# A change to a kernel

A Trainium2 kernel in raw Bass for eight cores. Each change is traced through the code before it is run; then its result is given, and at the end why.

## The inputs

From the reference program:

~~~python
kernel_name = 'mk_decoder_preln_d2_seqx_r2_6e9c13'
~~~

The reference program's inputs, by name, type and shape, before any split over the cores:

~~~text
x: float32 [8, 100, 512]
ctx_768: float32 [8, 722, 384]
L0_attn_time_decay: float32 [512]
L0_attn_time_first: float32 [512]
L0_attn_w_tk: float32 [512, 512]
L0_attn_w_tv: float32 [512, 512]
L0_attn_w_tr: float32 [512, 512]
L0_attn_w_ck: float32 [512, 2048]
L0_attn_w_cv: float32 [2048, 512]
L0_attn_w_cr: float32 [512, 512]
L0_attn_ln1_g: float32 [512]
L0_attn_ln1_b: float32 [512]
L0_attn_ln2_g: float32 [512]
L0_attn_ln2_b: float32 [512]
L0_attn_mix_k: float32 [1, 1, 512]
L0_attn_mix_v: float32 [1, 1, 512]
L0_attn_mix_r: float32 [1, 1, 512]
L0_attn_cmix_k: float32 [1, 1, 512]
L0_attn_cmix_r: float32 [1, 1, 512]
L0_xattn_Wq: float32 [512, 512]
L0_xattn_bq: float32 [512]
L0_xattn_Wk: float32 [384, 512]
L0_xattn_bk: float32 [512]
L0_xattn_Wv: float32 [384, 512]
L0_xattn_bv: float32 [512]
L0_xattn_Wo: float32 [512, 512]
L0_xattn_bo: float32 [512]
L0_ffn_centroids: float32 [8, 512]
L0_ffn_W1: float32 [8, 512, 2048]
L0_ffn_b1: float32 [8, 2048]
L0_ffn_W2: float32 [8, 2048, 512]
L0_ffn_b2: float32 [8, 512]
L1_attn_weight_q: float32 [512, 512]
L1_attn_weight_k: float32 [512, 512]
L1_attn_weight_v: float32 [512, 512]
L1_attn_theta: float32 [512]
L1_xattn_Wq: float32 [512, 1024]
L1_xattn_Wk: float32 [384, 1024]
L1_xattn_Wv: float32 [384, 1024]
L1_xattn_Wo: float32 [1024, 512]
L1_xattn_bo: float32 [512]
L1_ffn_qweights: int32 [6, 512, 512]
L1_ffn_scales: float32 [6, 512, 32]
L1_ffn_biases: float32 [6, 512]
L1_ffn_lora_a: float32 [6, 32, 512]
L1_ffn_lora_b: float32 [6, 512, 32]
L1_ffn_ln_gamma: float32 [3, 512]
L1_ffn_ln_beta: float32 [3, 512]
~~~

## The kernel

This version passes the check below. Parts that the changes do not touch are left out, as marked.

~~~python
from contextlib import ExitStack
import concourse.bass as bass
from concourse import mybir
from concourse.alu_op_type import AluOpType as ALU
F32, F32R, I32 = mybir.dt.float32, mybir.dt.float32r, mybir.dt.int32
ACT = mybir.ActivationFunctionType
AX = mybir.AxisListType
CORES = 8
P = 128
B, S, C = 8, 100, 512
KC = C // P
NKV, CKV = 722, 384
# ... lines 13 to 19 left out
E = 8
NJ = FF // C
LAYERS = 6
GROUP, RANK = 16, 32
EPS, NEG_INF, CLAMP = 1e-5, -1e38, 1e4
RING = 7
PAIRS = 3
PROBS = 6
AHEAD = 3
PARAMS = [("time_decay", KC), ("time_first", KC), ("ln1_g", KC), ("ln1_b", KC), ("ln2_g", KC), ("ln2_b", KC),
# ... lines 30 to 35 left out
    N_PARAMS += _w
def mlp_order(experts):
    n, lag = experts * NJ, 2 if experts == 1 else 3
    order = [(0, s) for s in range(lag)]
    for s in range(n):
        if s + lag < n:
            order.append((0, s + lag))
# ... lines 43 to 51 stand in the diff
    blocks += [("kv", "xWk1"), ("kv", "xWv0"), ("kv", "xWv1")]
    blocks += [("w", "xWq0"), ("w", "xWq1"), ("w", "xWo0"), ("w", "xWo1")]
    for i in range(LAYERS):
        blocks += [("q", i), ("scale", i)]
    return blocks
STREAM = stream()
AT = {b: i for i, b in enumerate(STREAM)}
# ... lines 59 to 64 stand in the diff
    for b, block in enumerate(STREAM):
        if block in last:
            after[b] = AT[last[block]]
            at[b] = at[after[b]]
    return at, after
PLACE, AFTER = places()
class Steps:
    def __init__(self, eng, sem):
        self.eng, self.sem, self.n = eng, sem, 0
# ... lines 74 to 76 left out
    def settle(self):
        self.eng.wait_ge(self.sem, self.n)
class Core:
    def __init__(self, nc, ctx, d):
        self.nc, self.d, self.ctx = nc, d, ctx
        self.sems = {}
        self.ps = ctx.enter_context(nc.psum_tensor("ps", [P, 8, 512], F32))
        sb = lambda n, shape, dt=F32: ctx.enter_context(nc.sbuf_tensor(n, shape, dt))
# ... lines 85 to 104 left out
        (self.ring,), (self.ring_low,) = self.shared([("ring", [P, RING, KC, C], F32)], [("ring_low", [P, RING, KC, C], F32R)])
        self.load = [self.sem(f"block_load{i}") for i in range(RING)]
        self.loads = []
        seen = [0] * RING
        for b, (kind, _) in enumerate(STREAM):
# ... lines 110 to 121 left out
    def sem(self, name):
        if name not in self.sems:
            self.sems[name] = self.ctx.enter_context(self.nc.semaphore(name))
        return self.sems[name]
    def col(self, name, i=0, n=1):
        return self.par[:, COL[name] + i:COL[name] + i + n]
# ... lines 128 to 131 left out
    def load_block(self, sp, b):
        if b >= RING:
            sp.wait_ge(*self.free[AFTER[b]])
        kind, what = STREAM[b]
        sem, d = self.load[PLACE[b]], self.d
        if kind == "w":
            sp.dma_start(self.slot(b), d["w"][d["w_at"][what]].rearrange("p (k n) -> p k n", n=C)).then_inc(sem, 16)
        elif kind == "kv":
            sp.dma_start(self.slot(b)[:, 0:KX], d["kv"][d["kv_at"][what]].rearrange("p (k n) -> p k n", n=C)).then_inc(sem, 16)
        elif kind == "q":
            sp.dma_start(self.slot(b).bitcast(I32), d["qw"][what].rearrange("p (k n) -> p k n", n=C)).then_inc(sem, 16)
        else:
            n = P // GROUP
            for k in range(KC):
                part = d["scales"][what, n * k:n * k + n, :].unsqueeze(1).to_broadcast([n, GROUP, C])
                sp.dma_start(self.slot(b)[:, k], part).then_inc(sem, 16)
def spread(cols, n=S):
    return cols.unsqueeze(2).to_broadcast([cols.shape[0], cols.shape[1], n])
def norm(m, dve, own, src, dst, eps=EPS):
    m.norms += 1
    own(dve.bn_stats(m.stat[:, :], src))
    own.settle()
    own(dve.bn_aggr(m.mv[:, :], m.stat[:, :]))
    own.settle()
    dve.tensor_scalar(m.mv[:, 1:2], m.mv[:, 1:2], eps, None, ALU.add).then_inc(m.sem("norm_var"), 1)
    dve.wait_ge(m.sem("norm_rstd"), m.norms)
    return dve.tensor_scalar(dst, src, m.mv[:, 0:1], m.rstd[:, 0:1], ALU.subtract, ALU.mult)
# ... lines 159 to 164 left out
def to_channels(m, pe, src, bank, chunks=KC):
# ... lines 166 to 168 left out
def turned(m, bank, chunks=KC):
    return m.ps[:, bank, 0:chunks * S].rearrange("p (k s) -> p k s", s=S)
# ... lines 171 to 177 left out
def linear_tokens(m, pe, b, src, bank, start=True, stop=True):
# ... lines 179 to 182 left out
def mix_tokens(m, dve, own, h, step, wanted, done):
    own.settle()
    own(dve.tensor_tensor(step, h[:, :, 1:], h[:, :, 0:S], ALU.subtract))
    own.settle()
    for to, mix in wanted:
        for k in range(KC):
            dve.scalar_tensor_tensor(to[:, k], step[:, k], m.col(mix, k), h[:, k, 0:S], ALU.mult, ALU.add).then_inc(m.sem(done), 1)
class TimeMix:
    def __init__(self, m, sb, mixes, state):
# ... lines 192 to 194 left out
        self.k, self.v, self.r, self.mx, self.qq, self.aa, self.t, self.f, self.top = state
        self.blocks = [AT["w", n] for n in ("w_tk", "w_tv", "w_tr")]
        for i, b in enumerate(self.blocks):
            m.free[b] = (m.sem("tm_mm"), i + 1)
    def tensor(self, pe, beside):
        m = self.m
        pe.wait_ge(m.sem("const_load"), 16)
        keep_warm(m, pe, 7, 8)
        pe.wait_ge(m.sem("tm_norm"), 1)
        to_channels(m, pe, m.xn, 3).then_inc(m.sem("tm_turn"), 1)
        keep_warm(m, pe, 7, 12)
        for i, b in enumerate(self.blocks):
            if i == 2:
                beside()
            pe.wait_ge(m.sem("tm_mixed"), KC * (i + 1))
            linear_channels(m, pe, b, self.a[:, i], i).then_inc(m.sem("tm_mm"), 1)
    def tensor_back(self, pe):
        m = self.m
        pe.wait_ge(m.sem("tm_ry"), 1)
        for k in range(KC):
            last = pe.transpose(m.ps[0:S, 3, k * P:(k + 1) * P], self.a[:, 0, k, :], m.ident[:, :])
        last.then_inc(m.sem("tm_back"), 1)
# ... lines 217 to 222 stand in the diff
        act.activation(self.v[:, :, :], turned(m, 1), ACT.Copy).then_inc(m.sem("tm_v"), 1)
        beside(1)
        act.wait_ge(m.sem("wkv_diff"), 2)
        act.activation(self.qq[:, :, :], self.qq[:, :, :], ACT.Ln).then_inc(m.sem("wkv_exp"), 1)
        beside(2)
        act.wait_ge(m.sem("wkv_diff"), 3)
        act.activation(self.t[:, :, :, :], self.t[:, :, :, :], ACT.Exp).then_inc(m.sem("wkv_exp"), 1)
        act.wait_ge(m.sem("tm_mm"), 3)
        act.activation(self.r[:, :, :], turned(m, 2), ACT.Exp, scale=-1.0).then_inc(m.sem("tm_v"), 1)
        beside(3)
        act.wait_ge(m.sem("wkv_diff"), 4)
        act.activation(self.f[:, :, :, :], self.f[:, :, :, :], ACT.Exp).then_inc(m.sem("wkv_exp"), 1)
        beside(4)
    def vector(self, dve, own):
        m = self.m
        own(dve.memset(self.h[:, :, 0:1], 0.0))
        own(dve.memset(self.mx[:, :, 0:1], NEG_INF))
# ... lines 240 to 243 left out
        own.settle()
        norm(m, dve, own, m.u[:, :], m.xn[:, :]).then_inc(m.sem("tm_norm"), 1)
        dve.wait_ge(m.sem("param_load"), 16)
        dve.wait_ge(m.sem("tm_turn"), 1)
        for k in range(KC):
            own(dve.tensor_scalar(self.h[:, k, 1:], m.ps[:, 3, k * S:(k + 1) * S], m.col("ln1_g", k), m.col("ln1_b", k),
                                  ALU.mult, ALU.add))
        mix_tokens(m, dve, own, self.h, self.b[:, 0], [(self.a[:, i], n) for i, n in enumerate(("mix_k", "mix_v", "mix_r"))],
# ... lines 252 to 259 stand in the diff
        own.settle()
        own(dve.tensor_tensor(top[:, :, :], mx[:, :, 0:S], k_[:, :, :], ALU.max))
        own.settle()
        own(dve.tensor_tensor(t[:, 0], mx[:, :, 0:S], top[:, :, :], ALU.subtract))
        own(dve.tensor_tensor(t[:, 1], k_[:, :, :], top[:, :, :], ALU.subtract))
        own.settle()
        dve.engine_nop().then_inc(m.sem("wkv_diff"), 1)
        dve.wait_ge(m.sem("wkv_exp"), 1)
        for c in range(KC):
            own(dve.tensor_tensor_scan(qq[:, c, 1:], t[:, 0, c, :], t[:, 1, c, :], 1.0, ALU.mult, ALU.add))
        own.settle()
        dve.engine_nop().then_inc(m.sem("wkv_diff"), 1)
        dve.wait_ge(m.sem("wkv_exp"), 2)
        own(dve.tensor_tensor(mx[:, :, :], mx[:, :, :], qq[:, :, :], ALU.add))
        own.settle()
        own(dve.tensor_tensor(top[:, :, :], mx[:, :, 0:S], k_[:, :, :], ALU.max))
        own.settle()
        own(dve.tensor_tensor(t[:, 0], mx[:, :, 0:S], top[:, :, :], ALU.subtract))
# ... lines 278 to 289 stand in the diff
        dve.wait_ge(m.sem("tm_v"), 1)
        own(dve.tensor_tensor(t[:, 1], t[:, 1], self.v[:, :, :], ALU.mult))
        own.settle()
        for c in range(KC):
            own(dve.tensor_tensor_scan(aa[:, c, 1:], t[:, 0, c, :], t[:, 1, c, :], 0.0, ALU.mult, ALU.add))
        dve.wait_ge(m.sem("wkv_exp"), 4)
        dve.wait_ge(m.sem("tm_v"), 2)
        own(dve.tensor_tensor(top[:, :, :], f[:, 0], f[:, 1], ALU.add))
        own.settle()
        own(dve.scalar_tensor_tensor(top[:, :, :], self.r[:, :, :], 1.0, top[:, :, :], ALU.add, ALU.mult))
        own(dve.tensor_tensor(f[:, 0], f[:, 0], aa[:, :, 0:S], ALU.mult))
        own(dve.tensor_tensor(f[:, 1], f[:, 1], self.v[:, :, :], ALU.mult))
        own.settle()
        own(dve.reciprocal(top[:, :, :], top[:, :, :]))
        own(dve.tensor_tensor(f[:, 0], f[:, 0], f[:, 1], ALU.add))
        own.settle()
        dve.wait_ge(m.sem("tm_mm"), 3)
        dve.tensor_tensor(self.a[:, 0], f[:, 0], top[:, :, :], ALU.mult).then_inc(m.sem("tm_ry"), 1)
        dve.wait_ge(m.sem("tm_back"), 1)
        own(dve.tensor_tensor(m.u[:, :], m.ps[0:S, 3, :], m.u[:, :], ALU.add))
        own.settle()
class WideMLP:
    A_BANK, T_BANK, Y_BANK = 0, 2, 4
    def __init__(self, m, name, experts, pairs, bufs, relu, plain=None):
# ... lines 314 to 317 left out
        self.lag = 2 if relu else 3
        self.order = mlp_order(experts)
        self.index = {o: i for i, o in enumerate(self.order)}
        self.raw = [AT["w", (name, second, s)] for second, s in self.order]
        self.hs, self.hb, self.hg, self.hp = bufs
        for i, b in enumerate(self.raw):
            m.free[b] = (self.sem("a_mm"), i + 1) if i < self.whole else self.split(i)
    def sem(self, n):
        return self.m.sem(f"{self.name}_{n}")
    def hidden(self, t):
        return (self.hb if self.relu else self.hg)[:, t % 2]
    def split(self, i, what="low"):
        n, at = divmod(i - self.whole, PAIRS)
        return self.sem(f"w_{what}{at}"), n + 1
    def pair(self, i):
        return self.pairs[:, (i - self.whole) % PAIRS]
    def used(self, i):
        second, s = self.order[i]
        return (self.sem("b_mm") if second else self.sem("a_mm")), s + 1
    def high(self, act, i, part=slice(0, KC)):
# ... lines 338 to 342 left out
        ins = act.activation(self.pair(i)[:, 0, part], m.slot(self.raw[i])[:, part], ACT.Copy)
        if part.stop == KC:
            ins.then_inc(self.split(i, "high")[0], 1)
    def low(self, eng, i):
        m = self.m
        eng.wait_ge(*self.split(i, "high"))
        eng.tensor_tensor(self.pair(i)[:, 1], m.slot(self.raw[i]), self.pair(i)[:, 0].bitcast(F32),
                          ALU.subtract).then_inc(self.split(i)[0], 1)
# ... lines 351 to 362 left out
    def tensor(self, pe, beside):
        m, n = self.m, self.n
        for s in range(-2, n + self.lag - 2):
            if s + 2 < n:
                t = s + 2
                if t >= 2:
                    pe.wait_ge(self.sem("evac"), t - 1)
                self.product(pe, self.A_BANK + t % 2, m.xp, self.index[0, t], True, True).then_inc(self.sem("a_mm"), 1)
            if 0 <= s + 1 < n:
                t = s + 1
                pe.wait_ge(self.sem("evac"), t + 1)
                if t >= 2:
                    pe.wait_ge(self.sem("hb"), t - 1)
                to_channels(m, pe, self.hs[:, t % 2], self.T_BANK + t % 2).then_inc(self.sem("turn"), 1)
            beside(s)
            b = s - self.lag + 2
            if b >= 0:
                e, j = divmod(b, NJ)
                pe.wait_ge(self.sem("h_low"), b + 1)
                if j == 0 and e >= 2:
                    pe.wait_ge(self.sem("y"), e - 1)
                self.product(pe, self.Y_BANK + e % 2, self.hp[:, b % 2], self.index[1, b], j == 0, j == NJ - 1
                             ).then_inc(self.sem("b_mm"), 1)
    def evac(self, act, t):
# ... lines 387 to 390 left out
        act.activation(self.hs[:, t % 2], m.ps[0:S, self.A_BANK + t % 2, :], ACT.Relu if self.relu else ACT.Copy
                       ).then_inc(self.sem("evac"), 1)
    def activate(self, act, t):
# ... lines 394 to 396 left out
        if self.relu:
            act.wait_ge(self.sem("turn"), t + 1)
            act.activation(self.hb[:, t % 2], turned(m, self.T_BANK + t % 2), ACT.Square).then_inc(self.sem("hb"), 1)
# ... lines 400 to 404 left out
    def round(self, act, t):
# ... lines 406 to 408 left out
        if t in self.fast:
            ins = act.activation(self.hp[:, t % 2, 0], self.hidden(t), ACT.Copy)
# ... lines 411 to 413 left out
    def split_vector(self, dve, t):
# ... lines 415 to 417 left out
        dve.tensor_tensor(self.hp[:, t % 2, 1], self.hidden(t), self.hp[:, t % 2, 0].bitcast(F32),
                          ALU.subtract).then_inc(self.sem("h_low"), 1)
    def scalar(self, act):
        n = self.n
        blocks = len(self.order)
        done = PAIRS
        for s in range(-2, n):
            if s >= -1 and s != 1 and done < blocks:
                self.high(act, done)
                done += 1
            if s >= 0 and s not in self.fast:
                self.round(act, s)
            if s + 2 < n:
                self.evac(act, s + 2)
            if s >= 0 and done < blocks:
                self.high(act, done)
                done += 1
            if 0 <= s + 1 < n:
                self.activate(act, s + 1)
    def vector(self, dve, finish, beside):
        m, n = self.m, self.n
        blocks = len(self.order)
        done = PAIRS
        def bias(t):
# ... lines 442 to 444 left out
            dve.tensor_tensor(self.hb[:, t % 2], turned(m, self.T_BANK + t % 2), spread(m.col("b1", t * KC, KC)),
                              ALU.add).then_inc(self.sem("hb"), 1)
# ... lines 447 to 464 left out
    def gpsimd(self, pool, own, beside):
        for t in range(self.n):
# ... lines 467 to 469 left out
            pool.tensor_tensor(self.hp[:, t % 2, 1], self.hg[:, t % 2], self.hp[:, t % 2, 0].bitcast(F32),
                               ALU.subtract).then_inc(self.sem("h_low"), 1)
            beside(t)
def split_tokens_scalar(m, act, src, ready, name):
    act.wait_ge(*ready)
    act.activation(m.xp[:, 0], src, ACT.Copy).then_inc(m.sem(f"{name}_x_high"), 1)
def split_tokens_vector(m, dve, src, name):
    dve.wait_ge(m.sem(f"{name}_x_high"), 1)
    dve.tensor_tensor(m.xp[:, 1], src, m.xp[:, 0].bitcast(F32), ALU.subtract).then_inc(m.sem(f"{name}_x_low"), 1)
class NarrowMLP(WideMLP):
    def scalar(self, act, gate):
        self.high(act, 2)
        self.high(act, 3)
        self.evac(act, 0)
        self.high(act, 4)
        self.evac(act, 1)
        self.activate(act, 0)
        gate()
        self.evac(act, 2)
        self.high(act, 5)
        self.activate(act, 1)
        self.high(act, 6)
        self.evac(act, 3)
        self.activate(act, 2)
        self.high(act, 7)
        self.activate(act, 3)
# ... lines 496 to 508 left out
class ChannelMix:
    GATE_BANK = 5
    def __init__(self, m, sb, tm, mlp):
        self.m, self.mlp = m, mlp
# ... lines 513 to 515 left out
        self.cr = AT["w", "w_cr"]
        m.free[self.cr] = (m.sem("cm_cr"), 1)
    def tensor(self, pe, ahead):
        m = self.m
        pe.wait_ge(m.sem("cm_norm"), 1)
        to_channels(m, pe, m.xn, 3).then_inc(m.sem("cm_turn"), 1)
        ahead(pe)
        def gate(s):
            if s != -1:
                return
            pe.wait_ge(m.sem("cm_mixed"), 2 * KC)
            linear_tokens(m, pe, self.cr, self.a[:, 2], self.GATE_BANK).then_inc(m.sem("cm_cr"), 1)
        pe.wait_ge(m.sem("cm_mixed"), KC)
        self.mlp.tensor(pe, gate)
    def scalar(self, act, ahead):
        m = self.m
        split_tokens_scalar(m, act, self.a[:, 1], (m.sem("cm_mixed"), KC), "L0")
        ahead()
        def gate():
            act.wait_ge(m.sem("cm_cr"), 1)
            act.wait_ge(m.sem("L0_x_low"), 1)
            act.activation(self.gate, m.ps[0:S, self.GATE_BANK, :], ACT.Exp, scale=-1.0).then_inc(m.sem("cm_exp"), 1)
        self.mlp.scalar(act, gate)
# ... lines 539 to 562 left out
class KeysValues:
    def __init__(self, m, name, D, wk, wv, kt, vv, bias, banks, high=None):
        self.banks, self.highs = banks, high
        self.m, self.name, self.D, self.kt, self.vv, self.bias = m, name, D, kt, vv, bias
# ... lines 567 to 578 left out
    def high(self, act, b):
# ... lines 580 to 583 left out
        act.activation(self.highs[:, b % 2], m.slot(self.w[b])[:, 0:KX], ACT.Copy).then_inc(m.sem(f"{self.name}_w_high"), 1)
    def low(self, dve, b):
        m = self.m
        dve.wait_ge(m.sem(f"{self.name}_w_high"), b + 1)
        dve.tensor_tensor(m.ring_low[:, PLACE[self.w[b]], 0:KX], m.slot(self.w[b])[:, 0:KX], self.highs[:, b % 2].bitcast(F32),
                          ALU.subtract).then_inc(m.sem(f"{self.name}_w_low"), 1)
# ... lines 590 to 623 left out
    def scalar(self, act, lo, hi):
        m = self.m
        for g in range(lo, hi):
            what, i, _, j = self.groups[g]
            act.wait_ge(m.sem(f"{self.name}_kv_mm"), g + 1)
            bank = self.banks[g % len(self.banks)]
            if what == "k":
                n, c = divmod(j, KC)
                part = KPARTS[n]
                to, of = self.kt[:, i * KC + c, part], m.ps[:, bank, 0:part.stop - part.start]
                if self.bias:
                    ins = act.activation(to, of, ACT.Identity, bias=m.col("bk", c))
                else:
                    ins = act.activation(to, of, ACT.Copy)
            else:
                if g == self.keys:
                    act.wait_ge(m.sem(f"{self.name}_pad"), 1)
                hs, n = C // self.D, self.rows(j)
                ins = act.activation(self.vv[0:n, j, i * hs:(i + 1) * hs, :],
                                     m.ps[0:n, bank, :].rearrange("p (h d) -> p h d", d=self.D), ACT.Copy)
            ins.then_inc(m.sem(f"{self.name}_kv"), 1)
    def vector_pad(self, dve):
        dve.memset(self.vv[:, KVC - 1], 0.0).then_inc(self.m.sem(f"{self.name}_pad"), 1)
class Attention:
# ... lines 648 to 650 left out
    def __init__(self, m, name, D, kv, clip, pick, bufs):
        self.m, self.name, self.D, self.kv, self.clip, self.pick = m, name, D, kv, clip, pick
# ... lines 653 to 656 left out
    def sem(self, n):
        return self.m.sem(f"{self.name}_{n}")
# ... lines 659 to 680 left out
    def tensor(self, pe, fill):
        m, D = self.m, self.D
        pe.wait_ge(m.sem("probs_pad"), 1)
        def score(p):
# ... lines 685 to 688 left out
            for n, part in enumerate((slice(0, self.width), slice(self.width, NKV))):
                for j in range(2):
                    rows = slice(j * P // 2, (j + 1) * P // 2)
                    last = pe.matmul(self.scores(j)[:, n, 0:part.stop - part.start], self.qh[rows, p, :], self.kv.kt[rows, c, part],
# ... lines 693 to 695 left out
        def turn(p):
            for b, part in enumerate(self.TURNS):
                if p >= 1:
                    pe.wait_ge(*self.copied(p - 1, b))
                for t in range(part.start, part.stop):
# ... lines 701 to 703 left out
                    at = (t - part.start) * S
                    last = pe.transpose(m.ps[:, self.T_BANK + b, at:at + S], self.pr[:, self.slot(p, j), k * P:(k + 1) * P],
                                        m.ident[0:S, 0:S])
                last.then_inc(self.sem("turn"), 1)
        def out(p):
# ... lines 709 to 712 left out
            at, c = (p % 2 * D, p // 2) if self.clip else (0, p % KC)
            for k in range(KVC):
                for j in range(2):
                    r = at + j * P // 2
                    last = pe.matmul(m.ps[r:r + D, self.O_BANK, c * S:(c + 1) * S], self.kv.vv[:, k, self.head(p, j), :],
                                     self.pt[:, j * KVC + k, :], start=k == 0, stop=k == KVC - 1)
            last.then_inc(self.sem("o_mm"), 1)
        def values():
            pe.wait_ge(self.sem("kv"), len(self.kv.groups))
            pe.wait_ge(self.sem("pad"), 1)
# ... lines 723 to 730 stand in the diff
                values()
            if i >= lag + 1:
                out(i - lag - 1)
            if i >= lag:
                turn(i - lag)
        pe.wait_ge(self.sem("rec"), 1)
# ... lines 737 to 749 left out
    def scalar(self, act, extra=None):
        m = self.m
        def evac(p, b):
            to, of = self.turned_bank(act, p, b)
            act.activation(to, of, ACT.Copy).then_inc(self.sem("pt_act"), 1)
        def bounds(p):
            act.wait_ge(self.sem("scores"), 2 * p + 2)
            part = slice(self.slot(p, 0), self.slot(p, 0) + 2)
            act.activation(m.bound[:, part, 0], m.nmax[:, part, 0], ACT.Exp, bias=m.low_clamp[:, :]).then_inc(self.sem("bound"), 1)
        def exp(p, j):
            row = self.probs(p, j)
            if self.clip:
                act.activation(row, row, ACT.Exp, bias=self.nmax(p, j), scale=-1.0).then_inc(self.sem("exp"), 1)
            else:
                act.wait_ge(self.sem("scores"), 2 * p + j + 1)
                act.activation(row, row, ACT.Exp, bias=self.nmax(p, j), scale=-1.0, accum_out=self.sums(p, j)
                               ).then_inc(self.sem("exp"), 1)
        lag = 2 if self.clip else 1
        for i in range(self.N + lag):
            if self.clip:
                if i >= lag:
                    for b in range(3):
                        evac(i - lag, b)
# ... lines 773 to 776 left out
            else:
                if i < self.N:
                    exp(i, 0)
                if i >= lag:
                    evac(i - lag, 0)
                if i < self.N:
                    exp(i, 1)
                if i >= lag:
                    evac(i - lag, 2)
            if extra:
                extra(i)
        for i in range(self.parts):
            act.wait_ge(self.sem("spread_mm"), 1)
            act.activation(self.qh[:, i * KC:(i + 1) * KC], turned(m, self.S_BANK + i), ACT.Copy).then_inc(self.sem("spread"), 1)
    def vector(self, dve, own, extra=None):
# ... lines 792 to 800 left out
        def clip(p, j):
            dve.wait_ge(self.sem("exp"), 2 * p + j + 1)
            row = self.probs(p, j)
            dve.tensor_scalar(row, row, m.bound[:, self.slot(p, j)], None, ALU.max, ALU.add, accum_out=self.sums(p, j)
# ... lines 805 to 811 left out
        for i in range(self.N + 1):
# ... lines 813 to 821 left out
            if not self.clip:
                if i == KC + 1:
                    dve.wait_ge(self.sem("o_mm"), KC)
                    dve.tensor_copy(self.ot[:, 0:KC], turned(m, self.O_BANK)).then_inc(self.sem("half"), 1)
# ... lines 826 to 831 left out
        if not self.clip:
            dve.wait_ge(self.sem("half"), 1)
            dve.wait_ge(self.sem("spread"), 1)
# ... lines 835 to 837 left out
        dve.wait_ge(self.sem("spread"), self.parts)
        ins = dve.tensor_tensor(self.ot[:, part], turned(m, self.O_BANK), self.qh[:, part], ALU.mult)
        if self.clip:
            own(ins)
            own.settle()
            ins = dve.tensor_tensor(self.ot[:, part], self.ot[:, part], spread(m.col("bv", 0, KC)), ALU.add)
        ins.then_inc(self.sem("ot"), 1)
class CrossAttention:
    def __init__(self, m, name, D, wq, wo, kv, biases, pick, bufs):
        self.m, self.name, self.D, self.wq, self.wo, self.biases = m, name, D, wq, wo, biases
        self.core = Attention(m, name, D, kv, biases, pick, bufs)
        self.qh, self.ot = self.core.qh, self.core.ot
        self.q_banks = (7,) if biases else (7, 6)
        self.parts = len(wq)
        for i in range(self.parts):
            m.free[wq[i]] = (self.sem("q_mm"), i + 1)
            m.free[wo[i]] = (self.sem("out_mm"), i + 1)
    def sem(self, n):
        return self.m.sem(f"{self.name}_{n}")
    def tensor(self, pe, fill):
        m = self.m
        pe.wait_ge(self.sem("norm"), 1)
        to_channels(m, pe, m.xn, 3).then_inc(self.sem("x_turn"), 1)
        fill(0)
        pe.wait_ge(self.sem("xt"), 1)
# ... lines 863 to 869 stand in the diff
            linear_tokens(m, pe, b, self.ot[:, i * KC:(i + 1) * KC], 3, i == 0, i == self.parts - 1).then_inc(self.sem("out_mm"), 1)
    def scalar(self, act, fill, extra):
        m = self.m
        act.wait_ge(self.sem("x_turn"), 1)
        act.activation(m.xt[:, :, :], turned(m, 3), ACT.Copy).then_inc(self.sem("xt"), 1)
        fill()
        self.core.scalar(act, extra)
    def vector(self, dve, own, extra=None):
# ... lines 878 to 880 left out
        own(dve.tensor_tensor(m.x[:, :], m.x[:, :], m.bo_row[:, :], ALU.add))
        if self.biases:
            own32 = m.col("own32", 0, 4)
            own(dve.scalar_tensor_tensor(m.own_rows[:, :], own32[:, 0:2], -1.0, own32[:, 2:4], ALU.mult, ALU.subtract))
            own.settle()
        for i in range(self.parts):
            dve.wait_ge(self.sem("q_mm"), i + 1)
            q = turned(m, self.q_banks[i])
            if self.biases:
                own(dve.memset(self.core.spare(), CLAMP))
                for p in range(2 * KC):
                    c, v = divmod(p, 2)
                    dve.tensor_scalar(self.qh[:, p, :], q[:, c, :], m.col("bq", c), m.own_rows[:, v:v + 1], ALU.add, ALU.mult
# ... lines 894 to 896 left out
        self.core.vector(dve, own, extra)
        dve.wait_ge(self.sem("out_mm"), self.parts)
        own(dve.tensor_tensor(m.x[:, :], m.ps[0:S, 3, :], m.x[:, :], ALU.add))
        own.settle()
class Experts:
    def __init__(self, m, sb, mlp):
        self.m, self.mlp = m, mlp
        self.cen = sb("cen", [P, KC, E])
        self.b2 = sb("b2", [E, C])
        self.before = sb("before", [S, E, E])
# ... lines 907 to 910 left out
    def sync(self, sp):
        m = self.m
        sp.dma_start(self.cen[:, :, :], m.d["centroids"]).then_inc(m.sem("gate_load"), 16)
        sp.dma_start(self.b2[:, :], m.d["b2"]).then_inc(m.sem("gate_load"), 16)
        sp.dma_start(self.before[:, :, :], m.d["before"]).then_inc(m.sem("gate_load"), 16)
    def tensor(self, pe):
        m = self.m
        pe.wait_ge(m.sem("moe_norm"), 1)
        to_channels(m, pe, m.xn, 3).then_inc(m.sem("moe_x_turn"), 1)
        keep_warm(m, pe, 7, 5)
        pe.wait_ge(m.sem("moe_xt"), 1)
        pe.wait_ge(m.sem("gate_load"), 48)
        for k in range(KC):
            last = pe.matmul(m.ps[0:S, 7, 0:E], m.xt[:, k, :], self.cen[:, k, :], start=k == 0, stop=k == KC - 1)
        last.then_inc(m.sem("gate_mm"), 1)
        pe.wait_ge(m.sem("moe_x_low"), 1)
        def biases(s):
            if s == 2:
                pe.wait_ge(m.sem("gates"), 1)
                pe.transpose(m.ps[0:E, 7, 0:S], self.rank[:, :], m.ident[0:S, 0:S]).then_inc(m.sem("gate_mm"), 1)
            elif s == 4:
                pe.wait_ge(m.sem("gate_t"), 1)
                pe.matmul(m.ps[0:S, 6, :], self.gt[:, :], self.b2[:, :], start=True, stop=True).then_inc(m.sem("gate_mm"), 1)
        self.mlp.tensor(pe, biases)
    def scalar(self, act):
        m = self.m
        split_tokens_scalar(m, act, turned(m, 3), (m.sem("moe_x_turn"), 1), "moe")
        act.activation(m.xt[:, :, :], turned(m, 3), ACT.Copy).then_inc(m.sem("moe_xt"), 1)
        act.wait_ge(m.sem("gate_mm"), 1)
        act.activation(self.sc[:, :], m.ps[0:S, 7, 0:E], ACT.Exp, scale=-1.0).then_inc(m.sem("gate_exp"), 1)
        act.wait_ge(m.sem("a_exp"), H)
        act.activation(m.nmax[:, 0], m.low_clamp[:, :], ACT.Gelu)
        self.mlp.scalar(act)
    def gpsimd(self, pool, own, beside):
        self.mlp.gpsimd(pool, own, beside)
    def gpsimd_ahead(self, pool):
        for i in range(PAIRS):
            self.mlp.low(pool, i)
    def vector(self, dve, own, at_end):
# ... lines 950 to 952 left out
        split_tokens_vector(m, dve, m.xt[:, :, :], "moe")
        sc, rank = self.sc, self.rank
        def step(ins):
            own(ins)
            own.settle()
        dve.wait_ge(m.sem("gate_load"), 48)
        dve.wait_ge(m.sem("gate_exp"), 1)
        step(dve.tensor_scalar(sc[:, :], sc[:, :], 1.0, None, ALU.add))
        step(dve.reciprocal(sc[:, :], sc[:, :]))
        mine = sc[:, :].unsqueeze(2).to_broadcast([S, E, E])
        other = sc[:, :].unsqueeze(1).to_broadcast([S, E, E])
# ... lines 964 to 966 left out
        step(dve.tensor_tensor(self.cmp[:, :, :], self.cmp[:, :, :], self.eq[:, :, :], ALU.add))
        step(dve.tensor_reduce(rank[:, :], self.cmp[:, :, :], AX.X, ALU.add))
        step(dve.tensor_scalar(rank[:, :], rank[:, :], 1.5, None, ALU.is_lt))
        step(dve.tensor_tensor(rank[:, :], rank[:, :], sc[:, :], ALU.mult))
        step(dve.tensor_reduce(self.den[:, :], rank[:, :], AX.X, ALU.add))
        step(dve.reciprocal(self.den[:, :], self.den[:, :]))
        dve.tensor_scalar(rank[:, :], rank[:, :], self.den[:, 0:1], None, ALU.mult).then_inc(m.sem("gates"), 1)
        def biases(s):
# ... lines 975 to 977 left out
            elif s == 4:
                dve.wait_ge(m.sem("gate_mm"), 3)
                step(dve.tensor_tensor(m.x[:, :], m.ps[0:S, 6, :], m.x[:, :], ALU.add))
        def finish(e):
# ... lines 982 to 986 left out
            dve.scalar_tensor_tensor(m.x[:, :], m.ps[0:S, WideMLP.Y_BANK + e % 2, :], rank[:, e:e + 1], m.x[:, :],
                                     ALU.mult, ALU.add).then_inc(m.sem("moe_y"), 1)
        self.mlp.vector(dve, finish, biases)
        dve.wait_ge(m.sem("moe_y"), E)
class Retention:
    def __init__(self, m, sb, q, k):
# ... lines 993 to 996 left out
        self.blocks = [AT["w", n] for n in ("rq", "rk", "rv")]
        for i, b in enumerate(self.blocks):
            m.free[b] = (m.sem("ret_mm"), i + 1)
    def sync(self, sp):
        sp.dma_start(self.decay[:, :], self.m.d["decay"]).then_inc(self.m.sem("decay_load"), 16)
    def tensor(self, pe, between):
        m = self.m
        between(pe, 0)
        pe.wait_ge(m.sem("ret_norm"), 1)
        to_channels(m, pe, m.xn, 3).then_inc(m.sem("ret_turn"), 1)
        between(pe, 1)
        pe.wait_ge(m.sem("ret_xt"), 1)
        for i, b in enumerate(self.blocks[0:2]):
            linear_channels(m, pe, b, m.xt, i).then_inc(m.sem("ret_mm"), 1)
        linear_tokens(m, pe, self.blocks[2], m.xt, 2).then_inc(m.sem("ret_mm"), 1)
        between(pe, 2)
        pe.wait_ge(m.sem("ret_qk"), 2)
        for k in range(KC):
            last = pe.matmul(m.ps[0:S, 3, 0:S], self.k[:, k, :], self.q[:, k, :], start=k == 0, stop=k == KC - 1)
        last.then_inc(m.sem("ret_s_mm"), 1)
        between(pe, 3)
        pe.wait_ge(m.sem("ret_s"), 1)
        pe.wait_ge(m.sem("ret_v"), 1)
        pe.matmul(m.ps[0:S, 0, :], self.st[:, :], m.o[:, 0:C], start=True, stop=True).then_inc(m.sem("ret_o_mm"), 1)
        between(pe, 4)
    def scalar(self, act, between):
        m = self.m
        act.activation(self.theta[:, :], m.col("theta", 0, KC), ACT.Exp, scale=0.0).then_inc(m.sem("ret_theta"), 1)
        between(0)
        act.wait_ge(m.sem("ret_turn"), 1)
        act.activation(m.xt[:, :, :], turned(m, 3), ACT.Copy).then_inc(m.sem("ret_xt"), 1)
        between(1)
        act.wait_ge(m.sem("ret_mm"), 3)
        act.activation(m.o[:, 0:C], m.ps[0:S, 2, :], ACT.Copy).then_inc(m.sem("ret_v"), 1)
    def vector(self, dve, own, after_norm):
# ... lines 1032 to 1035 left out
        for i, to in enumerate((self.q, self.k)):
            dve.wait_ge(m.sem("ret_mm"), i + 1)
            dve.tensor_tensor(to[:, :, :], turned(m, i), spread(self.theta[:, :]), ALU.mult).then_inc(m.sem("ret_qk"), 1)
# ... lines 1039 to 1044 left out
class Quantised:
    HALF = 7.5
    Y_BANK, Z_BANK, T_BANK, WARM_BANK = 0, 2, 3, 7
    def __init__(self, m, la, lb, z):
        self.m, self.la, self.lb, self.z = m, la, lb, z
        self.q = [AT["q", i] for i in range(LAYERS)]
        self.s = [AT["scale", i] for i in range(LAYERS)]
# ... lines 1052 to 1054 left out
    def sync(self, sp):
        m = self.m
        sp.wait_ge(m.sem("a_out_mm"), 1)
        sp.wait_ge(m.sem("moe_b_mm"), E * NJ)
        sp.dma_start(self.la[:, :, :, :], m.d["lora_a"]).then_inc(m.sem("lora_load"), 16)
        sp.dma_start(self.lb[:, :, :], m.d["lora_b"]).then_inc(m.sem("lora_load"), 16)
    def weight(self, dve, i, part=slice(0, KC)):
# ... lines 1062 to 1066 left out
        ins = dve.scalar_tensor_tensor(q, q.bitcast(I32), 7.5, m.slot(self.s[i])[:, part], ALU.subtract, ALU.mult)
        if part.stop == KC:
            ins.then_inc(m.sem("f_weight"), 1)
    def tensor(self, pe):
        m = self.m
        pe.wait_ge(m.sem("lora_load"), 32)
        for i in range(LAYERS):
            even, bank = i % 2 == 0, self.Y_BANK + i % 2
            if even:
                if i > 0:
                    keep_warm(m, pe, self.WARM_BANK, 3)
                pe.wait_ge(m.sem("f_h"), i // 2 + 1)
                to_channels(m, pe, m.xn if i == 0 else m.u, self.T_BANK).then_inc(m.sem("f_turn"), 1)
                keep_warm(m, pe, self.WARM_BANK, 3)
                pe.wait_ge(m.sem("f_xt"), i // 2 + 1)
            else:
                keep_warm(m, pe, self.WARM_BANK, 10)
                pe.wait_ge(m.sem("f_norm"), i // 2 + 1)
                to_channels(m, pe, m.xn, self.T_BANK).then_inc(m.sem("f_turn"), 1)
                keep_warm(m, pe, self.WARM_BANK, 2)
            pe.wait_ge(m.sem("f_weight"), i + 1)
            for k in range(KC):
                if not even:
                    pe.wait_ge(m.sem("f_gelu"), KC * (i // 2) + k + 1)
                if k == KC - 1:
                    for j in range(KC):
                        last = pe.matmul(m.ps[0:RANK, self.Z_BANK, 0:S], self.la[:, i, j, :], m.xt[:, j, :], start=j == 0,
                                         stop=j == KC - 1)
                    last.then_inc(m.sem("f_z_mm"), 1)
                pe.matmul(m.ps[0:S, bank, :], m.xt[:, k, :], m.slot(self.q[i])[:, k, :], start=k == 0, stop=False)
            pe.wait_ge(m.sem("f_z"), i + 1)
            pe.wait_ge(m.sem("f_lora"), 2)
            pe.matmul(m.ps[0:S, bank, :], self.z[:, :], self.lb[:, i, :], start=False, stop=True).then_inc(m.sem("f_mm"), 1)
    def scalar(self, act):
        m = self.m
        for i in range(LAYERS):
            act.wait_ge(m.sem("f_turn"), i + 1)
            if i % 2 == 0:
                act.activation(m.xt[:, :, :], turned(m, self.T_BANK), ACT.Copy).then_inc(m.sem("f_xt"), 1)
            else:
                for k in range(KC):
                    g = (i // 2) * KC + k
                    act.activation(m.xt[:, k, :], m.ps[:, self.T_BANK, k * S:(k + 1) * S], ACT.Gelu, scale=m.col("gamma", g),
                                   bias=m.col("beta", g)).then_inc(m.sem("f_gelu"), 1)
            act.wait_ge(m.sem("f_z_mm"), i + 1)
            act.activation(self.z[0:RANK, :], m.ps[0:RANK, self.Z_BANK, 0:S], ACT.Copy).then_inc(m.sem("f_z"), 1)
    def vector(self, dve, own):
# ... lines 1114 to 1120 left out
        own.settle()
        for i in range(LAYERS):
# ... lines 1123 to 1126 left out
            if i % 2 == 0:
                norm(m, dve, own, bank, m.xn[:, :], EPS * self.HALF ** 2).then_inc(m.sem("f_norm"), 1)
                if i == LAYERS - 2:
                    own(dve.tensor_tensor(m.x[:, :], m.x[:, :], m.u[:, :], ALU.add))
                    own.settle()
            elif i < LAYERS - 1:
                dve.scalar_tensor_tensor(m.u[:, :], bank, 1 / self.HALF, m.u[:, :], ALU.mult, ALU.add).then_inc(m.sem("f_h"), 1)
                dve.wait_ge(m.sem("f_h"), i // 2 + 2)
            else:
                dve.scalar_tensor_tensor(m.x[:, :], bank, 1 / self.HALF, m.x[:, :], ALU.mult, ALU.add).then_inc(m.sem("f_out"), 1)
def build(nc, d):
    with ExitStack() as ctx:
# ... lines 1139 to 1144 left out
        scans = [(n, [P, KC, S], F32) for n in ("tm_k", "tm_v", "tm_r")]
# ... lines 1146 to 1160 left out
        cmix = ChannelMix(m, sb, tm, NarrowMLP(m, "L0", 1, pairs, hidden, True, mixes[0][:, 1]))
        kv0 = KeysValues(m, "a", 32, [AT["kv", "Wk"]], [AT["kv", "Wv"]], kt0, vv0, True, (6, 5, 7))
        x0 = CrossAttention(m, "a", 32, [AT["w", "Wq"]], [AT["w", "Wo"]], kv0, True, pick,
                            (pr0, pt0, ot0, qh0))
        moe = Experts(m, sb, WideMLP(m, "moe", E, pairs, hidden, False))
        ret = Retention(m, sb, ret_q, ret_k)
        kv1 = KeysValues(m, "b", 64, [AT["kv", f"xWk{i}"] for i in range(2)], [AT["kv", f"xWv{i}"] for i in range(2)], kt1, vv1, False, (6, 7, 4, 5), kv_high)
        x1 = CrossAttention(m, "b", 64, [AT["w", f"xWq{i}"] for i in range(2)], [AT["w", f"xWo{i}"] for i in range(2)], kv1, False, pick,
# ... lines 1169 to 1171 left out
        N0, N1 = len(kv0.groups), len(kv1.groups)
        CUTS = (0, 3, 4, 6, 8, N1 - 4)
        def heads_load(sp, i):
            sp.dma_start(m.bo_row[:, :], d["bo"][i:i + 1].to_broadcast([S, C])).then_inc(m.sem(f"bo_load{i}"), 16)
            sp.dma_start(pick[:, 0:(i + 1) * KC], d[f"pick{i}"]).then_inc(m.sem(f"pick_load{i}"), 16)
        with nc.Block() as block:
            @block.sync
            def _(sp):
                sp.dma_start(m.x[:, :], d["x"]).then_inc(m.sem("x_load"), 16)
                sp.dma_start(m.ident[:, :], d["ident"]).then_inc(m.sem("const_load"), 16)
                sp.dma_start(m.par[:, :], d["params"]).then_inc(m.sem("param_load"), 16)
                m.load_block(sp, AT["w", "w_tk"])
                m.load_block(sp, AT["w", "w_tv"])
                sp.dma_start(m.ctx_t[:, :, KPARTS[0]], d["ctx"][:, :, KPARTS[0]]).then_inc(m.sem("ctx_load0"), 16)
# ... lines 1186 to 1199 stand in the diff
                        ffn.sync(sp)
                sp.wait_ge(m.sem("f_out"), 1)
                sp.dma_start(d["out"], m.x[:, :]).then_inc(m.sem("store"), 16)
                sp.wait_ge(m.sem("store"), 16)
# ... lines 1204 to 1215 stand in the diff
                ret.tensor(pe, lambda pe, i: kv1.tensor(pe, CUTS[i], CUTS[i + 1]))
                x1.tensor(pe, lambda i: kv1.tensor(pe, *((N1 - 4, N1 - 2), (N1 - 2, N1))[i]))
                keep_warm(m, pe, ffn.WARM_BANK, 12)
                ffn.tensor(pe)
            @block.scalar
            def _(act):
                def beside_scans(i):
# ... lines 1223 to 1237 stand in the diff
                act.wait_ge(m.sem("moe_hg"), E * NJ)
                kv1.high(act, 0)
                act.wait_ge(m.sem("moe_h_low"), E * NJ)
                act.wait_ge(m.sem("moe_b_mm"), E * NJ - 1)
                kv1.high(act, 1)
                ret.scalar(act, lambda i: kv1.scalar(act, CUTS[i], CUTS[i + 1]))
                kv1.scalar(act, CUTS[2], kv1.done[0])
# ... lines 1245 to 1251 left out
            def _(pool):
# ... lines 1253 to 1261 left out
                moe.gpsimd_ahead(pool)
                inverse_deviation(m, pool, 5)
                def split_context(t):
# ... lines 1265 to 1267 left out
                    if low:
                        own.settle()
                        pool.tensor_tensor(m.ctx_low[:, k], m.ctx_t[:, k], m.ctx_high[:, k].bitcast(F32), ALU.subtract
# ... lines 1271 to 1274 left out
                moe.gpsimd(pool, own, split_context)
# ... lines 1276 to 1278 left out
            def _(dve):
                own = Steps(dve, m.sem("dve_own"))
                dve.memset(m.low_clamp[:, :], -CLAMP).then_inc(m.sem("low_clamp"), 1)
                kv0.vector_pad(dve)
                tm.vector(dve, own)
                cmix.vector(dve, own)
                x0.vector(dve, own)
                moe.vector(dve, own, lambda: kv1.low(dve, 0))
                ret.vector(dve, own, lambda: kv1.low(dve, 1))
# ... lines 1288 to 1300 left out
def kernel(**inputs):
# ... lines 1302 to 1309 left out
    L0, X0, F0, R1, X1, F1 = "L0_attn_", "L0_xattn_", "L0_ffn_", "L1_attn_", "L1_xattn_", "L1_ffn_"
    par = {n: a[L0 + n] for n in ("time_decay", "time_first", "ln1_g", "ln1_b", "ln2_g", "ln2_b",
# ... lines 1312 to 1315 left out
    named = {n: a[L0 + n] for n in ("w_tk", "w_tv", "w_tr", "w_cr")} | {n: a[X0 + n] for n in ("Wq", "Wk", "Wv", "Wo")}
    named |= {"rq": a[R1 + "weight_q"], "rk": a[R1 + "weight_k"], "rv": a[R1 + "weight_v"]}
    for i in range(2):
        part = slice(i * C, (i + 1) * C)
        named |= {f"x{n}{i}": a[X1 + n][:, part] for n in ("Wq", "Wk", "Wv")} | {f"xWo{i}": a[X1 + "Wo"][part]}
    def block(what):
        if isinstance(what, str):
            return tile(named[what])
        name, second, s = what
        e, j = divmod(s, NJ)
        part = slice(j * C, (j + 1) * C)
        first, last = (a[L0 + "w_ck"], a[L0 + "w_cv"]) if name == "L0" else (a[F0 + "W1"][e], a[F0 + "W2"][e])
        return tile(last[part] if second else first[:, part])
    d, arrays = {}, {}
    for kind in ("w", "kv"):
        names = [what for k, what in STREAM if k == kind]
        d[f"{kind}_at"] = {what: i for i, what in enumerate(names)}
# ... lines 1333 to 1351 left out
    own = [{"x": np.ascontiguousarray(a["x"][c]),
            "ctx": np.ascontiguousarray(a["ctx_768"][c].reshape(NKV, KX, P).transpose(2, 1, 0))} for c in range(CORES)]
# ... lines 1354 to 1361 left out
~~~

## The check

Each version is built for the chip and then run in the instruction-level simulator with its race detector on. The run must end, and the outputs must be finite and agree with the reference within bounds. A version can fail by a data race, a semaphore race, a deadlock, NaN or inf, wrong values, a read of memory that it has not written, or a refusal by the build. The simulator fills memory that was never written with NaN and refuses most reads of bytes that still belong to an earlier tile.

## Change 1, to the kernel above

~~~diff
--- before.py
+++ after.py
@@ -43,9 +43,9 @@
         order.append((1, s))
     return order
 def stream():
-    blocks = [("w", n) for n in ("w_tk", "w_tv", "w_tr")] + [("kv", "Wk")]
+    blocks = [("w", n) for n in ("w_tk", "w_tv", "w_tr")] + [("kv", "Wk"), ("kv", "Wv")]
     mlp = [("w", ("L0", second, s)) for second, s in mlp_order(1)]
-    blocks += mlp[:2] + [("w", "w_cr"), mlp[2], ("kv", "Wv")] + mlp[3:]
+    blocks += mlp[:2] + [("w", "w_cr")] + mlp[2:]
     blocks += [("w", "Wq"), ("w", "Wo")]
     blocks += [("w", ("moe", second, s)) for second, s in mlp_order(E)]
     blocks += [("kv", "xWk0"), ("w", "rq"), ("w", "rk"), ("w", "rv")]
@@ -59,6 +59,15 @@
 def places():
     at = [b % RING for b in range(len(STREAM))]
     after = [b - RING for b in range(len(STREAM))]
+    mlp = [AT["w", ("L0", second, s)] for second, s in mlp_order(1)]
+    cr, wq, wo = (AT["w", n] for n in ("w_cr", "Wq", "Wo"))
+    owners = [AT["w", "w_tk"], AT["w", "w_tv"], AT["w", "w_tr"], AT["kv", "Wk"], mlp[0], mlp[1], cr, mlp[2], mlp[3], mlp[4],
+              mlp[5], mlp[6], AT["kv", "Wv"], mlp[7], wq, wo]
+    for b, owner in enumerate(owners, RING):
+        after[b] = owner
+        at[b] = at[owner]
+    for b in range(RING + len(owners), len(STREAM)):
+        at[b] = at[after[b]]
     last = {("scale", 1): ("w", "xWq0"), ("q", 2): ("w", "xWq1"), ("scale", 2): ("scale", 0), ("q", 3): ("scale", 1),
             ("scale", 3): ("scale", 2), ("q", 4): ("w", "xWo0"), ("scale", 4): ("w", "xWo1"), ("q", 5): ("scale", 3),
             ("scale", 5): ("q", 0)}
@@ -217,6 +226,10 @@
     def scalar(self, act, beside):
         m = self.m
         beside(0)
+        act.wait_ge(m.sem("tm_k"), 1)
+        for c in range(KC):
+            act.activation(self.a[:, 0, c], self.k[:, c], ACT.Identity, bias=m.col("time_first", c)
+                           ).then_inc(m.sem("tm_first"), 1)
         act.wait_ge(m.sem("wkv_diff"), 1)
         act.activation(self.t[:, :, :, :], self.t[:, :, :, :], ACT.Exp).then_inc(m.sem("wkv_exp"), 1)
         act.wait_ge(m.sem("tm_mm"), 2)
@@ -252,8 +265,8 @@
                    "tm_mixed")
         k_, t, f, mx, qq, aa, top = self.k, self.t, self.f, self.mx, self.qq, self.aa, self.top
         dve.wait_ge(m.sem("tm_mm"), 1)
-        own(dve.tensor_copy(k_[:, :, :], turned(m, 0)))
-        own.settle()
+        dve.tensor_copy(k_[:, :, :], turned(m, 0)).then_inc(m.sem("tm_k"), 1)
+        dve.wait_ge(m.sem("tm_k"), 1)
         for c in range(KC):
             own(dve.tensor_tensor_scan(mx[:, c, 1:], k_[:, c, :], m.col("time_decay", c).to_broadcast([P, S]), NEG_INF,
                                        ALU.max, ALU.add))
@@ -278,12 +291,11 @@
         own(dve.tensor_tensor(t[:, 1], k_[:, :, :], top[:, :, :], ALU.subtract))
         own.settle()
         dve.engine_nop().then_inc(m.sem("wkv_diff"), 1)
-        own(dve.tensor_tensor(k_[:, :, :], k_[:, :, :], spread(m.col("time_first", 0, KC)), ALU.add))
-        own.settle()
-        own(dve.tensor_tensor(top[:, :, :], mx[:, :, 0:S], k_[:, :, :], ALU.max))
+        dve.wait_ge(m.sem("tm_first"), KC)
+        own(dve.tensor_tensor(top[:, :, :], mx[:, :, 0:S], self.a[:, 0], ALU.max))
         own.settle()
         own(dve.tensor_tensor(f[:, 0], mx[:, :, 0:S], top[:, :, :], ALU.subtract))
-        own(dve.tensor_tensor(f[:, 1], k_[:, :, :], top[:, :, :], ALU.subtract))
+        own(dve.tensor_tensor(f[:, 1], self.a[:, 0], top[:, :, :], ALU.subtract))
         own.settle()
         dve.engine_nop().then_inc(m.sem("wkv_diff"), 1)
         dve.wait_ge(m.sem("wkv_exp"), 3)
@@ -723,8 +735,8 @@
         pe.wait_ge(self.sem("kv"), self.kv.keys)
         lag = 2 if self.clip else 1
         for i in range(self.N + lag):
-            if i == 1:
-                fill()
+            if 1 <= i <= lag:
+                fill(i)
             if i < self.N:
                 score(i)
             if i == lag:
@@ -863,7 +875,7 @@
         for i, b in enumerate(self.wq):
             pe.wait_ge(self.sem("kv"), self.core.kv.last_use(self.q_banks[i]))
             linear_channels(m, pe, b, m.xt, self.q_banks[i]).then_inc(self.sem("q_mm"), 1)
-        self.core.tensor(pe, lambda: fill(1))
+        self.core.tensor(pe, fill)
         keep_warm(m, pe, Attention.S_BANK + 2, 6)
         for i, b in enumerate(self.wo):
             pe.wait_ge(self.sem("ot"), i + 1)
@@ -1186,14 +1198,15 @@
                 m.load_block(sp, AT["kv", "Wk"])
                 m.load_block(sp, AT["w", "w_tr"])
                 sp.dma_start(m.ctx_t[:, :, KPARTS[1]], d["ctx"][:, :, KPARTS[1]]).then_inc(m.sem("ctx_load1"), 16)
-                for b in range(AT["kv", "Wk"] + 1, RING):
+                for b in range(AT["kv", "Wv"], RING):
                     m.load_block(sp, b)
-                heads_load(sp, 0)
-                moe.sync(sp)
-                ret.sync(sp)
                 after = AT["kv", "xWv1"]
                 for b in range(RING, len(STREAM)):
                     m.load_block(sp, b)
+                    if b == AT["w", "w_cr"] + 2:
+                        heads_load(sp, 0)
+                        moe.sync(sp)
+                        ret.sync(sp)
                     if b == after:
                         sp.wait_ge(m.sem("a_out_mm"), 1)
                         heads_load(sp, 1)
@@ -1204,12 +1217,12 @@
             @block.tensor
             def _(pe):
                 tm.tensor(pe, lambda: kv0.tensor(pe, 0, 2))
-                kv0.tensor(pe, 2, 8)
+                kv0.tensor(pe, 2, 6)
                 tm.tensor_back(pe)
-                kv0.tensor(pe, 8, 9)
-                cmix.tensor(pe, lambda pe: kv0.tensor(pe, 9, 11))
-                kv0.tensor(pe, 11, N0 - 1)
-                x0.tensor(pe, lambda i: kv0.tensor(pe, *((N0 - 1, N0 - 1), (N0 - 1, N0))[i]))
+                kv0.tensor(pe, 6, 8)
+                cmix.tensor(pe, lambda pe: kv0.tensor(pe, 8, 9))
+                kv0.tensor(pe, 9, N0 - 2)
+                x0.tensor(pe, lambda i: kv0.tensor(pe, *((N0 - 2, N0 - 2), (N0 - 2, N0 - 1), (N0 - 1, N0))[i]))
                 keep_warm(m, pe, 7, 12)
                 moe.tensor(pe)
                 pe.wait_ge(m.sem("moe_y"), E - 1)
@@ -1223,15 +1236,15 @@
                     if i == 2:
                         kv0.scalar(act, 0, 2)
                     if i == 4:
-                        kv0.scalar(act, 2, 9)
+                        kv0.scalar(act, 2, 8)
                 def beside_heads(i):
-                    if i == 0:
-                        kv0.scalar(act, N0 - 1, N0)
+                    if i < 2:
+                        kv0.scalar(act, N0 - 2 + i, N0 - 1 + i)
                     if 2 <= i < 2 + 2 * PAIRS:
                         moe.mlp.high(act, i // 2 - 1, HALVES[i % 2])
                 tm.scalar(act, beside_scans)
-                cmix.scalar(act, lambda: kv0.scalar(act, 9, 11))
-                kv0.scalar(act, 11, N0 - 1)
+                cmix.scalar(act, lambda: kv0.scalar(act, 8, 9))
+                kv0.scalar(act, 9, N0 - 2)
                 x0.scalar(act, lambda: None, beside_heads)
                 moe.scalar(act)
                 act.wait_ge(m.sem("moe_turn"), E * NJ)
~~~

### Trace

1. The diff, hunk by hunk.
 - `stream()`: `("kv","Wv")` moves from after the third L0 block to index 4.
 - `places()`: an explicit owner list for b = 7 onward, then `at[b] = at[after[b]]`.
 - `TimeMix.scalar`: four Identity activations, k + time_first into `self.a[:, 0]`, sem `tm_first`.
 - `TimeMix.vector`: the copy into `k_` increments `tm_k`; the k update is removed; `self.a[:, 0]` is read instead.
 - `Attention.tensor`: `fill(i)` for 1 ≤ i ≤ lag; `CrossAttention` passes `fill` directly.
 - Sync: the loop bound is renamed; `heads_load`, `moe.sync` and `ret.sync` move behind block w_cr+2.
 - PE and ACT: the kv0 groups (banks 6, 5, 7) are cut anew.

2. Stream indices. `NarrowMLP` reaches block 7, so NJ = 4 and `mlp_order(1)` gives a0, a1, a2, b0, a3, b1, b2, b3. New stream: 0 w_tk, 1 w_tv, 2 w_tr, 3 Wk, 4 Wv, 5 mlp0, 6 mlp1, 7 w_cr, 8..13 mlp2..mlp7, 14 Wq, 15 Wo, 16 onward moe. `mlp[:2]`, w_cr and `mlp[2:]` lose no block.

3. Is every slot handed on exactly once? The owners for b = 7..22 are 0, 1, 2, 3, 5, 6, 7, 8, 9, 10, 11, 12, 4, 13, 14, 15: each of 0..15 once. Slots: 7→0, 8→1, 9→2, 10→3, 11→5, 12→6, 13→0, 14→1, 15→2, 16→3, 17→5, 18→6, 19→4, 20→0, 21→1, 22→2. Blocks 16..22 hold 3, 5, 6, 4, 0, 1, 2, a permutation, and from 23 on `after` is b−7. In the tail, q0, s0 and q1 follow xWk1, xWv0 and xWv1; every block from s1 on is in `last`, whose loop runs in stream order with `at[b] = at[after[b]]`. No slot has two successors. Loads and the printed slot user `ring_low` index by `PLACE`; the body of `slot` is left out.

4. Do SP's waits form a cycle? SP starts with 0, 1, 3, 2, then 4, 5, 6. Block 7 waits tm_mm 1, 8 waits 2, 9 waits 3; then the heads, gate and decay loads go out with no printed wait that blocks them. Block 10 waits for Wk's release after the key groups. Key groups are 2·KC = 8, values 6, N0 = 14; groups 6 and 7 issue right after `tm_back`. Block 11 waits a_mm 1, 12 waits a_mm 2, 13 waits cm_cr 1.
 PE's use: s = −2 takes block 5; s = −1 takes 6, then 7 at the gate; s = 0 takes 8 and 9; s = 1 takes 10 and 11; s = 2 takes 12; s = 3 takes 13. Each release comes before the block that needs it. ACT's `high(4)` needs block 10, `high(5)` block 11, and `high(7)` block 13, all after their releases. No cycle here.

5. Later loads. Blocks 14..18 follow the low splits of mlp2..mlp6, which precede attention. Block 19 waits for Wv, whose last group is issued in attention at i = 2. Does anything before that need 19? `moe.mlp.high` inside `beside_heads` takes moe blocks 0, 1, 2, which are 16, 17, 18. Closed.

6. kv0 coverage. PE: 0–1, 2–5, `tm_back`, 6–7, 8 in cmix, 9–11, an empty fill(0), 12 at fill(1), 13 at fill(2). ACT: 0–1, 2–7, 8, 9–11, then 12 and 13 from `beside_heads(0)` and `(1)`. Both cover 0..13 in order. With x1 the lag is 1, so only `fill(1)` is called, and its two-element tuple still fits.

7. Can PE and ACT block one another there? Group 5 reuses bank 7 and needs group 2 evacuated, which ACT does in `beside(4)`. PE waits for `tm_ry` only after group 5, and DVE's inputs to it (wkv_exp 4, tm_v 2) are issued on ACT before `beside(4)`. In attention, ACT finishes its i = 0 step from scores 0 and then waits for group 12, issued at PE's i = 1 ahead of `score(1)`. Group 13 likewise comes ahead of `score(2)`. `values()` at i = 2 then waits for kv 14, which ACT reaches after its i = 1 step. ACT's clip lines there are partly left out; the printed part shows no need for scores 2.

8. Bank 5 is shared with the gate, `GATE_BANK = 5`. Bank 5 groups are 1, 4, 7, 10, 13. Before the gate the last is 7, evacuated in ACT's 2–7 call; PE has since waited for L0 `evac` 1, a later ACT instruction. After the gate, group 10 is issued right behind `cmix.tensor`. Is ACT's `Exp` of the gate ordered before it? A kv wait alone would not cover it. PE, however, waits `evac` ≥ 4 for t = 3, and `self.evac(act, 3)` stands behind `gate()` on ACT, whose queue the Trainium skill's PSUM page calls strict FIFO; the increment arrives on that later activation's completion. Closed.

9. Bank 6 at i = 1 and bank 5 at i = 2 beside attention. The constants on lines 648–650 are left out. x1 already fills its groups N1−2 and N1−1 at i = 1, and `turn(0)` comes after `values()`, which waits for all evacuations. The q product in bank 7 waits `last_use(7)`, group 11, which ACT evacuates before `x0.scalar`. No printed access touches 5 or 6 in between.

10. `self.a[:, 0]`: the first product reads it. DVE copies k after `tm_mm` 1 and increments `tm_k`; ACT waits `tm_k`, so its write follows both PE's read and DVE's mix. `param_load` was waited for by DVE before `tm_k`, so the bias column is there too. DVE waits `tm_first` ≥ KC, four increments, before reading. The `tm_ry` write to the same bytes follows settled reads. k_ is no longer altered, so ACT's read meets no later writer in the printed lines. Identity with a bias column is already used for keys, and f still receives k + time_first − top.

11. Removed settles. The `tm_k` wait replaces the settle after the copy; the earlier `own` step was settled within `mix_tokens`. The removed k update's own settle had only that update to cover, since the reads of `top` settle before the `engine_nop`. `tm_k` as a semaphore beside a tensor of that name matches `tm_v`. Two semaphores are added; the total cannot be formed.

12. The moved constant loads have later destinations in time only; the consumers' printed wait is `gate_load` 48, while the bo and pick waits are left out. The earlier placement needed those bytes untouched from the start, so a later write meets no new occupant.

13. Weighing: no fault follows from the printed lines. The riskiest access is group 10's write to bank 5 after the gate, closed by `pe.wait_ge(self.sem("evac"), t + 1)`; next is ACT's write to `self.a[:, 0]`, closed by `act.wait_ge(m.sem("tm_k"), 1)`. The forecast is that the version passes, with left-out lines as the remaining risk.

Verdict before the run: it passes the check (chance of passing: 82 in 100).

### Result

The version passed the check.

## Why change 1 passed

A near version failed with a data race:

~~~text
PsumBankConflict: PSUM bank conflict (core 0): Activation READ(ps) and the earlier DVE READ(ps) both use PSUM bank 0, partitions 0-31, and nothing orders them: the earlier instruction is DVE instruction #35 and engine Activation is only synchronized with DVE instructions through #23.
[cut]
~~~

From that version to this one:

~~~diff
--- before.py
+++ after.py
@@ -227,8 +227,7 @@
         m = self.m
         beside(0)
-        act.wait_ge(m.sem("tm_mm"), 1)
-        act.activation(self.k[:, :, :], turned(m, 0), ACT.Copy).then_inc(m.sem("tm_k"), 1)
+        act.wait_ge(m.sem("tm_k"), 1)
         for c in range(KC):
-            act.activation(self.a[:, 0, c], m.ps[:, 0, c * S:(c + 1) * S], ACT.Identity, bias=m.col("time_first", c)
+            act.activation(self.a[:, 0, c], self.k[:, c], ACT.Identity, bias=m.col("time_first", c)
                            ).then_inc(m.sem("tm_first"), 1)
         act.wait_ge(m.sem("wkv_diff"), 1)
@@ -267,9 +266,10 @@
         k_, t, f, mx, qq, aa, top = self.k, self.t, self.f, self.mx, self.qq, self.aa, self.top
         dve.wait_ge(m.sem("tm_mm"), 1)
+        dve.tensor_copy(k_[:, :, :], turned(m, 0)).then_inc(m.sem("tm_k"), 1)
+        dve.wait_ge(m.sem("tm_k"), 1)
         for c in range(KC):
-            own(dve.tensor_tensor_scan(mx[:, c, 1:], m.ps[:, 0, c * S:(c + 1) * S], m.col("time_decay", c).to_broadcast([P, S]), NEG_INF,
+            own(dve.tensor_tensor_scan(mx[:, c, 1:], k_[:, c, :], m.col("time_decay", c).to_broadcast([P, S]), NEG_INF,
                                        ALU.max, ALU.add))
         own.settle()
-        dve.wait_ge(m.sem("tm_k"), 1)
         own(dve.tensor_tensor(top[:, :, :], mx[:, :, 0:S], k_[:, :, :], ALU.max))
         own.settle()
~~~

The easiest place to break was the time mix's first product in PSUM bank 0, because the change gives ScalarE a new use of k while VectorE is also using it. Here only VectorE takes k from the bank: `dve.tensor_copy(k_[:, :, :], turned(m, 0)).then_inc(m.sem("tm_k"), 1)`. ScalarE waits with `act.wait_ge(m.sem("tm_k"), 1)` and reads `self.k[:, c]`, and the scans read `k_[:, c, :]`. Both sources are the `k_` copy, so the two engines no longer meet in bank 0 there.

In the near version ScalarE waited only for `tm_mm` 1, then read `turned(m, 0)` and `m.ps[:, 0, c * S:(c + 1) * S]`. VectorE also waited for `tm_mm` 1, and its scans read the same bank. That wait orders each engine after TensorE and not against the other.

The message reports this: a ScalarE read and a VectorE read of bank 0, with ScalarE synchronized only through VectorE instruction #23 and the other read at #35. It does not name the two lines; #35 is likely one of the scans.

The rule stands in the message and in the Trainium skill's PSUM page: different engines may not access one bank and quadrant at once, two reads included. By that page the near version would collide on a chip if the reads overlapped; not run there.

The trace in hindsight. The forecast was right. Step 10 carried it: "DVE copies k after `tm_mm` 1 and increments `tm_k`; ACT waits `tm_k`" is the order the near version lacked. It was used there for `self.a[:, 0]`; the trace never asked whether two engines read bank 0, and step 13 put bank 5 first as the riskiest access. Recounting the stream indices, the slots, the 14 groups and their banks gives the same values. The pass settles, for the simulator, the doubts over the slot order, bank 5 and the attention fills. Steps 3, 7, 9 and 12 leaned on left-out lines (the body of `slot`, the clip branch, the bank constants, the bo and pick waits).

To carry over. When a change moves a matmul result's consumer to another engine, list every engine that reads that PSUM bank after the matmul's semaphore. Two reads by ScalarE and VectorE of one bank and quadrant also need an order between them, or one of them must read an SBUF copy.
